# Second edge table widened to 512-byte rows, with its records and addresses sharing one SBUF tensor and a smaller sentinel prefill

A Trainium2 kernel in raw Bass, reviewed for correctness before it was run.

## The reference

~~~python
import numpy as np
import jax
import jax.numpy as jnp
def _softmax(x, axis=-1):
    return jax.nn.softmax(x, axis=axis)
def _gelu(x):
    return jax.nn.gelu(x, approximate=True)
def _silu(x):
    return jax.nn.silu(x)
def _sigmoid(x):
    return jax.nn.sigmoid(x)
def _layernorm(x, axis=-1, eps=1e-05):
    m = jnp.mean(x, axis=axis, keepdims=True)
    v = jnp.var(x, axis=axis, keepdims=True)
    return (x - m) / jnp.sqrt(v + eps)
def _scatter_add(tgt, idx, src, axis=0):
    return tgt.at[idx].add(src)
def _segment_sum(src, seg, n):
    return jax.ops.segment_sum(src, seg, n)
kernel_name = 'mk_gnn_ffn_d2_gnn_r8_ff85ed'
def setup_inputs(seed: int=0):
    np.random.seed(seed)
    _w = jnp.asarray
    def _rec_inputs():
        import jax
        import jax.numpy as jnp
        _gk = jax.random.key(seed)
        x = -0.0003713 + 1 * jax.random.normal(jax.random.fold_in(_gk, 1), (6250, 256), jnp.float32)
        src = jax.random.randint(jax.random.fold_in(_gk, 2), (100000,), 0, 6250, jnp.int32)
        dst = jax.random.randint(jax.random.fold_in(_gk, 3), (100000,), 0, 6250, jnp.int32)
        _o = jnp.argsort(dst, stable=True)
        src = src[_o]
        dst = dst[_o]
        edge_weight = jax.random.uniform(jax.random.fold_in(_gk, 13), (100000,), jnp.float32, 0.0, 0.03125)
        return (x, src, dst, edge_weight)
    x, src, dst, edge_weight = _rec_inputs()
    def _L0_gnn_setup():
        import jax, jax.numpy as jnp
        import numpy as np
        N = 6250
        E = 200000
        D = 256
        H = 256
        EPS = 1e-05
        def _gnn_layer(x, row, col, W, b, g, beta):
            n = x.shape[0]
            neigh = x[col]
            agg = jax.ops.segment_sum(neigh, row, num_segments=n)
            deg = jax.ops.segment_sum(jnp.ones((row.shape[0],), x.dtype), row, num_segments=n)
            deg = jnp.maximum(deg, 1.0)[:, None]
            h = (x + agg / deg) @ W.T + b
            mu = jnp.mean(h, axis=-1, keepdims=True)
            var = jnp.mean(jnp.square(h - mu), axis=-1, keepdims=True)
            hn = (h - mu) * jax.lax.rsqrt(var + EPS) * g + beta
            return jax.nn.silu(hn)
        key = jax.random.key(seed)
        ks = jax.random.split(key, 12)
        x = jax.random.normal(ks[0], (N, D), dtype=jnp.float32)
        edge_index = jax.random.randint(ks[1], (2, E), 0, N, dtype=jnp.int32)
        s0 = 1.0 / np.sqrt(D)
        s1 = 1.0 / np.sqrt(H)
        W0 = jax.random.uniform(ks[2], (H, D), jnp.float32, -s0, s0)
        b0 = jax.random.uniform(ks[3], (H,), jnp.float32, -s0, s0)
        g0 = jnp.ones((H,), jnp.float32)
        beta0 = jnp.zeros((H,), jnp.float32)
        W1 = jax.random.uniform(ks[4], (H, H), jnp.float32, -s1, s1)
        b1 = jax.random.uniform(ks[5], (H,), jnp.float32, -s1, s1)
        g1 = jnp.ones((H,), jnp.float32)
        beta1 = jnp.zeros((H,), jnp.float32)
        return {'x': x, 'edge_index': edge_index, 'W0': W0, 'b0': b0, 'g0': g0, 'beta0': beta0, 'W1': W1, 'b1': b1, 'g1': g1, 'beta1': beta1}
    _L0_gnn_all = _L0_gnn_setup()
    _L0_gnn_in = {k: v for k, v in _L0_gnn_all.items() if k in ('W0', 'b0', 'g0', 'beta0', 'W1', 'b1', 'g1', 'beta1')}
    del _L0_gnn_all
    def _L0_ffn_setup():
        import jax, jax.numpy as jnp
        import numpy as np
        TOP_K = 2
        LN_EPS = 1e-05
        key = jax.random.key(seed)
        ks = jax.random.split(key, 8)
        B, S, D, E, H = (16, 1024, 256, 8, 1024)
        x = jax.random.normal(ks[0], (B, S, D), dtype=jnp.float32)
        Wr = jax.random.normal(ks[1], (D, E), dtype=jnp.float32) * 0.1
        br = jnp.zeros((E,), dtype=jnp.float32)
        ln_g = jnp.ones((E, D), dtype=jnp.float32)
        ln_b = jnp.zeros((E, D), dtype=jnp.float32)
        W1 = jax.random.normal(ks[2], (E, D, H), dtype=jnp.float32) * (1.0 / np.sqrt(D))
        b1 = jnp.zeros((E, H), dtype=jnp.float32)
        W2 = jax.random.normal(ks[3], (E, H, D), dtype=jnp.float32) * (1.0 / np.sqrt(H))
        b2 = jnp.zeros((E, D), dtype=jnp.float32)
        return {'x': x, 'Wr': Wr, 'br': br, 'ln_g': ln_g, 'ln_b': ln_b, 'W1': W1, 'b1': b1, 'W2': W2, 'b2': b2}
    _L0_ffn_all = _L0_ffn_setup()
    _L0_ffn_in = {k: v for k, v in _L0_ffn_all.items() if k in ('Wr', 'br', 'ln_g', 'ln_b', 'W1', 'b1', 'W2', 'b2')}
    del _L0_ffn_all
    def _L1_gnn_setup():
        import jax, jax.numpy as jnp
        import numpy as np
        N_NODES = 12500
        N_EDGES = 400000
        HIDDEN = 256
        key = jax.random.key(seed)
        ks = jax.random.split(key, 6)
        node_states = jax.random.normal(ks[0], (N_NODES, HIDDEN), dtype=jnp.float32)
        edge_src = jax.random.randint(ks[1], (N_EDGES,), 0, N_NODES, dtype=jnp.int32)
        edge_dst = jax.random.randint(ks[2], (N_EDGES,), 0, N_NODES, dtype=jnp.int32)
        edge_weight = jax.random.uniform(ks[3], (N_EDGES,), dtype=jnp.float32) / 32.0
        scale = 1.0 / np.sqrt(HIDDEN)
        W_self = jax.random.normal(ks[4], (HIDDEN, HIDDEN), dtype=jnp.float32) * scale
        W_msg = jax.random.normal(ks[5], (HIDDEN, HIDDEN), dtype=jnp.float32) * scale
        b_self = jnp.zeros((HIDDEN,), dtype=jnp.float32)
        b_msg = jnp.zeros((HIDDEN,), dtype=jnp.float32)
        ln_gamma = jnp.ones((HIDDEN,), dtype=jnp.float32)
        ln_beta = jnp.zeros((HIDDEN,), dtype=jnp.float32)
        return {'node_states': node_states, 'edge_src': edge_src, 'edge_dst': edge_dst, 'edge_weight': edge_weight, 'W_self': W_self, 'b_self': b_self, 'W_msg': W_msg, 'b_msg': b_msg, 'ln_gamma': ln_gamma, 'ln_beta': ln_beta}
    _L1_gnn_all = _L1_gnn_setup()
    _L1_gnn_in = {k: v for k, v in _L1_gnn_all.items() if k in ('W_self', 'b_self', 'W_msg', 'b_msg', 'ln_gamma', 'ln_beta')}
    del _L1_gnn_all
    def _L1_ffn_setup():
        import jax, jax.numpy as jnp
        import numpy as np
        B, S, D = (8, 512, 256)
        H = 4 * D
        CAPACITY = 0.5
        key = jax.random.key(seed)
        ks = jax.random.split(key, 6)
        x = jax.random.normal(ks[0], (B, S, D), dtype=jnp.float32)
        attention_mask = jnp.zeros((B, 1, 1, S), dtype=jnp.float32)
        wr = jax.random.normal(ks[1], (D, 1), dtype=jnp.float32) * 0.02
        br = jnp.zeros((1,), dtype=jnp.float32)
        w1 = jax.random.normal(ks[2], (D, H), dtype=jnp.float32) * 0.02
        b1 = jnp.zeros((H,), dtype=jnp.float32)
        w2 = jax.random.normal(ks[3], (H, D), dtype=jnp.float32) * 0.02
        b2 = jnp.zeros((D,), dtype=jnp.float32)
        return {'x': x, 'attention_mask': attention_mask, 'wr': wr, 'br': br, 'w1': w1, 'b1': b1, 'w2': w2, 'b2': b2}
    _L1_ffn_all = _L1_ffn_setup()
    _L1_ffn_in = {k: v for k, v in _L1_ffn_all.items() if k in ('attention_mask', 'wr', 'br', 'w1', 'b1', 'w2', 'b2')}
    del _L1_ffn_all
    return {'x': x, 'src': src, 'dst': dst, 'edge_weight': edge_weight, 'L0_gnn_W0': _L0_gnn_in['W0'], 'L0_gnn_b0': _L0_gnn_in['b0'], 'L0_gnn_g0': _L0_gnn_in['g0'], 'L0_gnn_beta0': _L0_gnn_in['beta0'], 'L0_gnn_W1': _L0_gnn_in['W1'], 'L0_gnn_b1': _L0_gnn_in['b1'], 'L0_gnn_g1': _L0_gnn_in['g1'], 'L0_gnn_beta1': _L0_gnn_in['beta1'], 'L0_ffn_Wr': _L0_ffn_in['Wr'], 'L0_ffn_br': _L0_ffn_in['br'], 'L0_ffn_ln_g': _L0_ffn_in['ln_g'], 'L0_ffn_ln_b': _L0_ffn_in['ln_b'], 'L0_ffn_W1': _L0_ffn_in['W1'], 'L0_ffn_b1': _L0_ffn_in['b1'], 'L0_ffn_W2': _L0_ffn_in['W2'], 'L0_ffn_b2': _L0_ffn_in['b2'], 'L1_gnn_W_self': _L1_gnn_in['W_self'], 'L1_gnn_b_self': _L1_gnn_in['b_self'], 'L1_gnn_W_msg': _L1_gnn_in['W_msg'], 'L1_gnn_b_msg': _L1_gnn_in['b_msg'], 'L1_gnn_ln_gamma': _L1_gnn_in['ln_gamma'], 'L1_gnn_ln_beta': _L1_gnn_in['ln_beta'], 'L1_ffn_attention_mask': _L1_ffn_in['attention_mask'], 'L1_ffn_wr': _L1_ffn_in['wr'], 'L1_ffn_br': _L1_ffn_in['br'], 'L1_ffn_w1': _L1_ffn_in['w1'], 'L1_ffn_b1': _L1_ffn_in['b1'], 'L1_ffn_w2': _L1_ffn_in['w2'], 'L1_ffn_b2': _L1_ffn_in['b2']}
def reference(x, src, dst, edge_weight, L0_gnn_W0, L0_gnn_b0, L0_gnn_g0, L0_gnn_beta0, L0_gnn_W1, L0_gnn_b1, L0_gnn_g1, L0_gnn_beta1, L0_ffn_Wr, L0_ffn_br, L0_ffn_ln_g, L0_ffn_ln_b, L0_ffn_W1, L0_ffn_b1, L0_ffn_W2, L0_ffn_b2, L1_gnn_W_self, L1_gnn_b_self, L1_gnn_W_msg, L1_gnn_b_msg, L1_gnn_ln_gamma, L1_gnn_ln_beta, L1_ffn_attention_mask, L1_ffn_wr, L1_ffn_br, L1_ffn_w1, L1_ffn_b1, L1_ffn_w2, L1_ffn_b2):
    import jax
    import jax.numpy as jnp
    def _L0_gnn_ref(x, edge_index, W0, b0, g0, beta0, W1, b1, g1, beta1):
        import jax, jax.numpy as jnp
        import numpy as np
        N = 6250
        E = 200000
        D = 256
        H = 256
        EPS = 1e-05
        def _gnn_layer(x, row, col, W, b, g, beta):
            n = x.shape[0]
            neigh = x[col]
            agg = jax.ops.segment_sum(neigh, row, num_segments=n)
            deg = jax.ops.segment_sum(jnp.ones((row.shape[0],), x.dtype), row, num_segments=n)
            deg = jnp.maximum(deg, 1.0)[:, None]
            h = (x + agg / deg) @ W.T + b
            mu = jnp.mean(h, axis=-1, keepdims=True)
            var = jnp.mean(jnp.square(h - mu), axis=-1, keepdims=True)
            hn = (h - mu) * jax.lax.rsqrt(var + EPS) * g + beta
            return jax.nn.silu(hn)
        row, col = (edge_index[0], edge_index[1])
        x = _gnn_layer(x, row, col, W0, b0, g0, beta0)
        x = _gnn_layer(x, row, col, W1, b1, g1, beta1)
        return x
    def _L0_ffn_ref(x, Wr, br, ln_g, ln_b, W1, b1, W2, b2):
        import jax, jax.numpy as jnp
        import numpy as np
        TOP_K = 2
        LN_EPS = 1e-05
        B, S, D = x.shape
        N = B * S
        xt = x.reshape(N, D)
        logits = xt @ Wr + br
        probs = jax.nn.softmax(logits, axis=-1)
        top_p, top_idx = jax.lax.top_k(probs, TOP_K)
        weights = top_p / top_p.sum(axis=-1, keepdims=True)
        mu = xt.mean(axis=-1, keepdims=True)
        var = ((xt - mu) ** 2).mean(axis=-1, keepdims=True)
        xn = (xt - mu) * jax.lax.rsqrt(var + LN_EPS)
        xe = xn[None, :, :] * ln_g[:, None, :] + ln_b[:, None, :]
        h = jax.nn.gelu(jnp.einsum('end,edh->enh', xe, W1) + b1[:, None, :], approximate=False)
        y = jnp.einsum('enh,ehd->end', h, W2) + b2[:, None, :]
        y_tok = jnp.transpose(y, (1, 0, 2))
        sel = jnp.take_along_axis(y_tok, top_idx[:, :, None], axis=1)
        out = (weights[:, :, None] * sel).sum(axis=1)
        return out.reshape(B, S, D)
    def _L1_gnn_ref(node_states, edge_src, edge_dst, edge_weight, W_self, b_self, W_msg, b_msg, ln_gamma, ln_beta):
        import jax, jax.numpy as jnp
        import numpy as np
        N_NODES = 12500
        N_EDGES = 400000
        HIDDEN = 256
        n = node_states.shape[0]
        gathered = edge_weight[:, None] * node_states[edge_src]
        aggregate = jax.ops.segment_sum(gathered, edge_dst, num_segments=n)
        updated = node_states @ W_self.T + b_self + aggregate @ W_msg.T + b_msg
        mean = jnp.mean(updated, axis=-1, keepdims=True)
        var = jnp.var(updated, axis=-1, keepdims=True)
        normed = (updated - mean) * jax.lax.rsqrt(var + 1e-05) * ln_gamma + ln_beta
        return jax.nn.gelu(normed, approximate=False)
    def _L1_ffn_ref(x, attention_mask, wr, br, w1, b1, w2, b2):
        import jax, jax.numpy as jnp
        import numpy as np
        B, S, D = (8, 512, 256)
        H = 4 * D
        CAPACITY = 0.5
        b, s, d = x.shape
        weights = (jnp.einsum('bsd,do->bso', x, wr) + br)[..., 0]
        k = max(1, int(CAPACITY * s))
        kk = k - 1 if k > 1 else 1
        _, idx = jax.lax.top_k(weights, k)
        sel_idx = idx[:, :kk]
        sel = jnp.take_along_axis(x, sel_idx[:, :, None], axis=1)
        h = jax.nn.gelu(jnp.einsum('bkd,dh->bkh', sel, w1) + b1)
        y = jnp.einsum('bkh,hd->bkd', h, w2) + b2
        w_sel = jnp.take_along_axis(weights, sel_idx, axis=1)
        y = y * w_sel[..., None]
        batch_idx = jnp.arange(b)[:, None]
        processed = jnp.zeros_like(x).at[batch_idx, sel_idx].set(y)
        return processed + x
    edge_index = jnp.stack([src, dst])
    x = x + _L0_gnn_ref(_layernorm(x, axis=-1), edge_index, L0_gnn_W0, L0_gnn_b0, L0_gnn_g0, L0_gnn_beta0, L0_gnn_W1, L0_gnn_b1, L0_gnn_g1, L0_gnn_beta1)
    x = x + _L0_ffn_ref(_layernorm(x, axis=-1)[None], L0_ffn_Wr, L0_ffn_br, L0_ffn_ln_g, L0_ffn_ln_b, L0_ffn_W1, L0_ffn_b1, L0_ffn_W2, L0_ffn_b2)[0]
    x = x + _L1_gnn_ref(_layernorm(x, axis=-1), src, dst, edge_weight, L1_gnn_W_self, L1_gnn_b_self, L1_gnn_W_msg, L1_gnn_b_msg, L1_gnn_ln_gamma, L1_gnn_ln_beta)
    x = x + _L1_ffn_ref(_layernorm(x, axis=-1)[None], L1_ffn_attention_mask, L1_ffn_wr, L1_ffn_br, L1_ffn_w1, L1_ffn_b1, L1_ffn_w2, L1_ffn_b2)[0]
    return x
_drawn_inputs = setup_inputs
def setup_inputs(seed=0):
    import zlib
    import numpy as np
    out = dict(_drawn_inputs(seed))
    spreads = {'L0_gnn_g0': (1.0, 0.2),
     'L0_gnn_beta0': (0.0, 0.1),
     'L0_gnn_g1': (1.0, 0.2),
     'L0_gnn_beta1': (0.0, 0.1),
     'L0_ffn_br': (0.0, 0.1),
     'L0_ffn_ln_g': (1.0, 0.2),
     'L0_ffn_ln_b': (0.0, 0.1),
     'L0_ffn_b1': (0.0, 0.1),
     'L0_ffn_b2': (0.0, 0.1),
     'L1_gnn_b_self': (0.0, 0.1),
     'L1_gnn_b_msg': (0.0, 0.1),
     'L1_gnn_ln_gamma': (1.0, 0.2),
     'L1_gnn_ln_beta': (0.0, 0.1),
     'L1_ffn_b1': (0.0, 0.8),
     'L1_ffn_b2': (0.0, 0.8)}
    factors = {'edge_weight': 3.339, 'L1_ffn_wr': 5.769, 'L1_ffn_w1': 7.031, 'L1_ffn_w2': 6.492}
    for name, (base, spread) in spreads.items():
        noise = np.random.default_rng([zlib.crc32(name.encode()), seed]).standard_normal(out[name].shape)
        drawn = base * np.exp(spread * noise) if base else spread * noise
        out[name] = jnp.asarray(drawn.astype(out[name].dtype))
    for name, factor in factors.items():
        out[name] = (out[name] * factor).astype(out[name].dtype)
    return out
~~~

## The kernel before

This version passed the check below.

Parts that the change does not touch are left out, as marked.

~~~python
from contextlib import ExitStack
import numpy as np
import concourse.bass as bass
from concourse import mybir
ALU = mybir.AluOpType
ACT = mybir.ActivationFunctionType
AX = mybir.AxisListType.X
F32 = mybir.dt.float32
BF16 = mybir.dt.bfloat16
F16 = mybir.dt.float16
U16 = mybir.dt.uint16
I32 = mybir.dt.int32
P = 128
N = 6250
D = 256
KB = D // P
H = 1024
HB = H // P
NT = -(-N // P)
LAST = N - (NT - 1) * P
E = 100000
EC = 784
EROWS = E // EC
ETAIL = E - EROWS * EC
EU = 7
GROUPS = 4
SU = GROUPS * EU
HALF, QUARTERS = 4, 4
CH = EC
PLAN = HALF * QUARTERS
PIECES = -(-(E // P + NT) // (2 * PLAN)) * 2 * PLAN
QW = CH
BLOCK = 112
BLOCKS = CH // BLOCK
SE = 7
FLYING = 7
SENT = 392
PLACED = EC - SENT
MID = EC // 2
EVEN = EROWS // 16 * 16
KEYBITS = 13
NONE = P
LOWBITS = 9
LOW = 1 << LOWBITS
EX = 8
TOP = 2
FT = 256
MOE_TILES = (TOP * N + EX * (FT - 1)) // FT
KEEP = N // 2 - 1
MOD_TILES = -(-KEEP // FT)
MOD_COLS = MOD_TILES * FT // P
EPS = 1e-5
ROUNDS, WAYS = 4, 15
U = 7
STEPS = NT // U
TWICE = 64 + NT
assert CH % SU == 0 and CH * P >= E and BLOCKS * BLOCK == CH and BLOCK < P and CH < 1 << 10
assert PLACED == MID and PLACED % U == 0
assert STEPS * U == NT and MOE_TILES % 2 == 0
class Chain:
    def __init__(self, eng, sem):
        self.eng, self.sem, self.n, self.base = eng, sem, 0, 0
    def done(self, ins):
# ... lines 64 to 75 left out
def gate(eng, sem, value, passed):
    eng.wait_ge(sem, value)
    eng.sem_inc(passed, 1)
def rows(dram, t, n=P):
    return dram[t * P:t * P + n, :]
def tiles(dram, a, b):
    return dram[a * P:b * P, :].rearrange("(t p) d -> p t d", p=P)
class Program:
    def __init__(self, nc, ctx):
        self.nc, self.ctx, self.names, self.stage = nc, ctx, 0, ""
    def sb(self, name, shape, dt=F32, ctx=None):
        return (ctx or self.ctx).enter_context(self.nc.sbuf_tensor(self.stage + name, shape, dt))
    def ps(self, name, shape, ctx):
        return ctx.enter_context(self.nc.psum_tensor(self.stage + name, shape, F32))
    def sem(self, name, ctx):
        return self.nc.alloc_semaphore(self.stage + name)
def sort_edges_and_normalize(p, io, dram):
    nc = p.nc
    with ExitStack() as ctx:
        key = [p.sb(f"key{k}", [P, EC], I32, ctx) for k in range(2)]
        weight = p.edge_weight[:, 0:EC]
        win_i = p.sb("win_i", [P, EC], I32, ctx)
        win = p.sb("win", [P, EC], F16, ctx)
        mask = p.sb("mask", [P, U, EC], F16, ctx)
        ones_row = p.plan[:, 0:MID // 2].bitcast(F16)
        pos = p.sb("pos", [P, EC], F32, ctx)
        pos_i = p.sb("pos_i", [P, EC], I32, ctx)
        lane = p.sb("lane", [P, EC], I32, ctx)
        local = p.sb("local_sh", [P, EC], I32, ctx)
        addr = [p.sb("addr0", [P, EC], I32, ctx), p.addr1]
        rec = [p.sb("rec0", [P, EC], I32, ctx)[:], p.rec1[:, :, 0]]
        running, base_i = pos_i[:].bitcast(F32), lane
        before = p.sb("before16", [P, P], F16, ctx)
        before_twice = p.plan[0:NT, MID // 2:MID // 2 + TWICE].bitcast(F32)
        strip = p.sb("strip", [P, NT - 1 + TWICE], F16, ctx)
        chosen = p.sb("chosen", [TWICE, NT], F16, ctx)
        total = p.sb("total", [P, 4], F32, ctx)
        full, start = (total[:, k:k + 1] for k in range(1, 3))
        room = p.acc[:].rearrange("p t d -> p (t d)")
        fill = room[:, 0:2 * QW].bitcast(I32)
        zero = room[:, 2 * QW:2 * QW + 4 * D]
        wload = room[:, 2 * QW + 4 * D:2 * QW + 4 * D + 4 * KB * D].rearrange("p (k b d) -> p k b d", k=4, b=KB)
        xb = p.xb
        norm = RowNorm(p, ctx, p.norm_end)
        spare = p.sb("spare", [P, 2 * U + 1], F32, ctx)
        used = 2 * QW + 4 * D + 4 * KB * D
        hot = room[:, used:used + U * (CH + 3 * P) // 2].bitcast(F16).rearrange("p (b c) -> p b c", b=U)
        used += U * (CH + 3 * P) // 2
        base = room[:, used:used + EC // 2].bitcast(F16)
        used += EC // 2
        edge_col, edge_lane = (p.edge_weight[:, k * PLACED:(k + 1) * PLACED] for k in range(2))
        edge_high, edge_low = (p.edge_row[:, k * PLACED:(k + 1) * PLACED].bitcast(F32) for k in range(2))
# ... lines 128 to 133 left out
        s_const, s_keys0, s_keys1, s_keyfill = s("s_const"), s("s_keys0"), s("s_keys1"), s("s_keyfill")
        s_dve, s_addr, s_fill, s_prefill = s("s_dve"), s("s_addr"), s("s_fill"), s("s_prefill")
        s_zero, s_xpad, s_x, s_xnout = s("s_zero"), s("s_xpad"), s("s_x"), s("s_xnout")
        scatter = Scatter(p, ctx, dram["table0"], addr[0], rec[0].unsqueeze(2))
# ... lines 138 to 150 left out
        AHEAD = 2
        @block.gpsimd
        def _(pool):
# ... lines 154 to 170 left out
            nc.gpsimd.iota(p.node_no[:], [[P, NT]], base=0, channel_multiplier=1,
                           allow_small_or_imprecise_dtypes=True).then_inc(s_const, 1)
            pool.wait_ge(s_prefill, 32)
            pool.wait_ge(s_addr, 1)
            scatter.run(pool, 0, SENT)
# ... lines 176 to 197 left out
        @block.sync
        def _(sp):
            def load(out, source, sem):
                for a, b in ((0, EVEN), (EVEN, EROWS)):
                    sp.dma_start(out[a:b, :], source[a * EC:b * EC].rearrange("(p c) -> p c", c=EC)).then_inc(sem, 16)
                sp.dma_start(out[EROWS:EROWS + 1, 0:ETAIL],
                             source[EROWS * EC:E].rearrange("(a c) -> a c", a=1)).then_inc(sem, 16)
            sp.wait_ge(s_keyfill, 1)
            load(key[0], io["src"], s_keys0)
            sp.wait_ge(s_keyfill, 2)
            load(key[1], io["dst"], s_keys1)
            sp.wait_ge(s_keyfill, 3)
            load(weight, io["edge_weight"], s_keys1)
            sp.wait_ge(s_fill, 1)
            sp.dma_start(dram["table0"].rearrange("(p q) a -> p (q a)", p=P), fill[:, 0:QW]).then_inc(s_prefill, 16)
            sp.dma_start(dram["table1"].rearrange("(p q) a -> p (q a)", p=P), fill[:, :]).then_inc(s_prefill, 16)
            sp.wait_ge(s_xpad, 1)
            sp.dma_start(xb[:, 0:NT - 1, :], tiles(io["x"], 0, NT - 1)).then_inc(s_x, 16)
            sp.dma_start(xb[0:LAST, NT - 1, :], rows(io["x"], NT - 1, LAST)).then_inc(s_x, 16)
            sp.wait_ge(s_zero, 1)
            zeros = 0
            for name in ("moe_in", "moe_out"):
                flat = dram[name].rearrange("(g r) d -> g (r d)", r=4)
                total = flat.shape[0]
                first = 0 if name.endswith("in") else total - P // 4
                for g in range(first, total, P):
                    n = min(P, total - g)
                    sp.dma_start(flat[g:g + n, :], zero[0:n, :]).then_inc(s_zero, 16)
                    zeros += 1
            send_steps(sp, norm.made(), dram["xn"], xb, s_xnout)
            sp.wait_ge(s_xnout, 16 * STEPS)
            small = 0
# ... lines 230 to 236 left out
        def _(pe):
            def place(slot, start=False, stop=False):
                for part in range(2):
                    for half in range(2):
# ... lines 241 to 300 left out
        def _(dve):
            c = Chain(dve, s_dve)
            M = TWICE
            def count(k):
# ... lines 305 to 311 left out
                for half in range(2):
                    cols = slice(half * MID, (half + 1) * MID)
                    c.link(nc.vector.tensor_tensor_scan(running[0:M, cols], ones_row[0:M, :], counted[0:M, half, 0:MID],
                                                        running[0:M, MID - 1:MID] if half else 0.0, ALU.mult, ALU.add))
                nc.vector.tensor_copy(full[0:M, :], running[0:M, EC - 1:EC]).then_inc(s_full, 1)
                dve.wait_ge(s_full, k + 1)
                c.done(nc.vector.tensor_tensor(running[0:M, :].rearrange("p (a c) -> p a c", a=2),
# ... lines 319 to 366 left out
            for k in range(2):
                nc.vector.memset(key[k][:], (NT + 14) * P).then_inc(s_keyfill, 1)
            nc.vector.memset(weight, 0.0).then_inc(s_keyfill, 1)
            nc.vector.memset(fill, NONE << KEYBITS).then_inc(s_fill, 1)
            nc.vector.memset(xb[:, NT - 1, :], 0.0).then_inc(s_xpad, 1)
            nc.vector.memset(zero, 0.0).then_inc(s_zero, 1)
# ... lines 373 to 381 left out
            for k in range(U):
                nc.vector.memset(spare[:, k:k + 1], 0.0).then_inc(s_counted, 1)
                nc.vector.memset(spare[:, U + k:U + k + 1], 0.0).then_inc(s_placed, 1)
            nc.vector.memset(spare[:, 2 * U:2 * U + 1], 0.0).then_inc(s_pos, 1)
            dve.wait_ge(s_const, 3)
            c.done(nc.vector.tensor_copy(before[:], p.before[:]))
            for a in (0, M - NT):
                c.done(nc.vector.tensor_copy(before_twice[:, a:a + NT], p.before[0:NT, 0:NT]))
            c.done(nc.vector.tensor_copy(chosen[0:NT, :], p.ident[0:NT, 0:NT]))
            c.done(nc.vector.tensor_scalar(chosen[M - NT:M, :], p.ident[M - NT:M, M - NT:M], float(LOW), None, ALU.mult))
            c.settle()
            nc.vector.memset(spare[:, 0:1], 0.0).then_inc(s_tools, 1)
            dve.wait_ge(s_keys0, 48)
            tile_numbers(0)
            count(0)
            dve.wait_ge(s_keys1, 96)
            c.done(nc.vector.tensor_copy(p.rec1[:].bitcast(F32)[:, :, 1], weight))
            c.link(nc.vector.tensor_tensor(rec[0], local[:], key[1][:], ALU.bitwise_or))
            rank(0)
            part = slice(0, SENT)
            places(part)
            address(0, part)
            rank(1)
            part = slice(SENT, EC)
            places(part)
            c.done(nc.vector.tensor_copy(edge_lane, lane[:, part]))
            c.done(nc.vector.tensor_copy(edge_col, win_i[:, part]))
            c.link(nc.vector.tensor_single_scalar(pos_i[:, part], rec[0][:, part], LOWBITS, ALU.arith_shift_right))
            c.done(nc.vector.tensor_single_scalar(lane[:, part], rec[0][:, part], LOW - 1, ALU.bitwise_and))
            c.done(nc.vector.tensor_scalar(edge_high, pos_i[:, part], -float(NONE << (KEYBITS - LOWBITS)), None, ALU.add))
            c.settle()
            c.link(nc.vector.tensor_copy(edge_low, lane[:, part]))
            tile_numbers(1)
            c.link(nc.vector.tensor_tensor(rec[1], local[:], key[0][:], ALU.bitwise_or))
            count(1)
            rank(2)
            places(slice(0, EC))
            address(1, slice(0, EC))
            dve.wait_ge(s_const, 6)
            dve.wait_ge(s_x, 32)
# ... lines 422 to 448 left out
class RowNorm:
    def __init__(self, p, ctx, room=None):
        self.p = p
        tag = f"n{p.names}"
# ... lines 453 to 459 left out
        self.s_shift, self.s_by_dve, self.s_by_act = (p.sem(tag + x, ctx) for x in ("s_shift", "s_by_dve", "s_by_act"))
    def take(self, row, t):
        return self.p.nc.vector.bn_stats(self.stats[:, bass.ds(t, 1), :].rearrange("p a s -> p (a s)"), row)
    def finish(self, dve, c, part=0, t=slice(0, NT), shift=False):
        v, st = self.p.nc.vector, self.stats[:, t, :]
        mean, half, var, rstd = (x[:, t] for x in (self.mean, self.half, self.var, self.rstd))
# ... lines 466 to 485 left out
    BY_DVE = 4
# ... lines 487 to 507 left out
def flat(ap):
    return ap.rearrange("p a d -> p (a d)")
def send_steps(sp, made, dram, buf, sem):
    with sp.Fori(0, STEPS) as i:
        for counted, per in made:
# ... lines 513 to 515 left out
class Binning:
    def __init__(self, p, ctx, bins, chunks):
        self.p, self.bins, self.chunks = p, bins, chunks
        tag = f"b{p.names}"
# ... lines 520 to 551 left out
    def starts(self, dve, c, k, shift, chunk):
# ... lines 553 to 569 left out
        c.link(nc.vector.tensor_tensor(self.start[:], self.start[:], self.cum[:], ALU.add))
    def table(self, dve, c, k, row):
        p, nc, B, M = self.p, self.p.nc, self.bins, self.chunks
        dve.wait_ge(self.s_cum, k + 1)
# ... lines 574 to 582 left out
def sum_over_edges(p, source, order, weighted, table, own=None, centre=()):
    nc, v = p.nc, p.nc.vector
    with ExitStack() as ctx:
# ... lines 586 to 616 left out
        if table is not None:
# ... lines 618 to 631 left out
            spot = onehot[:].rearrange("p k m -> p (k m)")
            local_i = spot[:, 0:CH].bitcast(I32)
            ended, counts, groups = (spot[0:NT, a:a + n] for a, n in
                                     ((CH, PIECES), (CH + PIECES, P), (CH + PIECES + P, CH // EU)))
            row_i = room[0:1, at:at + PIECES].bitcast(I32)
            at += PIECES
            cell, cell_i = p.sb("cell", [P, 5], F32, ctx), p.sb("cell_i", [P, 2], I32, ctx)
            s_raw, s_dve, s_table, s_dense, s_ended, s_started, s_tiles, s_turned, s_kept_flip, s_low, s_high = (
                s("u_" + x) for x in ("s_raw", "s_dve", "s_table", "s_dense", "s_ended", "s_started", "s_tiles", "s_turned",
                                      "s_kept_flip", "s_low", "s_high"))
            s_pick, s_picked, s_plan, s_placed, s_zeroed = (
                s("u_" + x) for x in ("s_pick", "s_picked", "s_plan", "s_placed", "s_zeroed"))
            early = 2 * fields * CH
            parts = [(0, 512), (512, PIECES)]
            count_row = banks[1][0:1, PIECES - 512:PIECES - 512 + CH // EU]
        block = ctx.enter_context(nc.Block())
        STEP = 2 * PLAN
        STEPE = PIECES // STEP
        PER = STEP // HALF
        assert STEPE > NT // 2
        def over_steps(eng, step):
            if own is None:
                with eng.Fori(0, STEPE) as i:
                    step(i, 0)
            else:
                with eng.Fori(0, NT // 2) as i:
                    step(i, 2)
                for i in range(NT // 2, STEPE):
                    step(i, NT % 2 if i == NT // 2 else 0)
        @block.sync
        def _(sp):
            if table is not None:
                sp.dma_start(raw, table.rearrange("(p q) a -> p q a", p=P)).then_inc(s_raw, 16)
                sp.wait_ge(s_plan, 3)
            def step(i):
                _, used = nc.values_load_multi_w_load_instructions(
                    freed[:, bass.ds(GROUPS * i, GROUPS)], (mybir.EngineType.SP,), min_val=0, max_val=PIECES // HALF,
                    skip_runtime_bounds_check_because="the table counts groups of four pieces, from one up")
                for h in range(GROUPS):
                    if not (isinstance(i, int) and h < 2):
                        sp.wait_ge(s_sum, at_least_one(sp, used[h], PIECES // HALF))
                        sp.sem_inc(s_free, 1)
                    gate(sp, s_got[h], 16 * EU * i + 16 * EU, s_landed)
            step(0)
            with sp.Fori(1, CH // SU) as i:
                step(i)
        @block.scalar
        def _(act):
            if table is not None:
                for k in range(fields):
                    act.wait_ge(s_turned, k + 1)
                    for a, n, bank in ((0, 512, 6), (512, BLOCKS * P - 512, 7)):
# ... lines 684 to 733 left out
        def _(pe):
            if table is not None:
# ... lines 736 to 739 left out
                def turn(k):
# ... lines 741 to 743 left out
                    last.then_inc(s_turned, 1)
                pe.wait_ge(s_dense, fields)
                turn(0)
                pe.wait_ge(s_started, 2)
# ... lines 748 to 810 left out
        def _(dve):
            def unpack(c):
                dve.wait_ge(s_raw, 16)
                whole = p.edge_local[:, 0:CH]
                if not weighted:
                    c.link(v.tensor_tensor(whole, whole, raw[:, :, 0], ALU.add))
                    c.link(v.tensor_copy(raw[:, :, 0], whole))
                v.tensor_single_scalar(p.edge_row[:], raw[:, :, 0], (1 << KEYBITS) - 1, ALU.bitwise_and).then_inc(s_table, 1)
                c.link(v.tensor_single_scalar(local_i, raw[:, :, 0], KEYBITS, ALU.arith_shift_right))
                v.tensor_copy(dense[0], local_i).then_inc(s_dense, 1)
                if weighted:
                    v.tensor_copy(dense[1], raw[:, :, 1].bitcast(F32)).then_inc(s_dense, 1)
            def ends_of_tiles(c):
                whole, at_start, at_end = cell[0:NT, 0:2], cell[0:NT, 2:3], cell[0:NT, 3:4]
# ... lines 825 to 909 left out
            for k in range(QUARTERS):
                build(k, k * HALF, k + 1)
            v.memset(spare[:, 0:2], 0.0).then_inc(s_added[HALF - 1], 1)
            if table is None:
                v.memset(p.acc[:], 0.0).then_inc(s_added[HALF - 1], 1)
            else:
                v.memset(spare[:, 2:4], 0.0).then_inc(s_added[HALF - 1], 1)
                dve.wait_ge(s_zeroed, 3)
            with dve.Fori(0, PIECES // PLAN) as g:
# ... lines 919 to 933 left out
BANK = [0, 1, 2, 0, 1, 2, 3]
class Project:
    def __init__(self, p, ctx, rhs, cols, put, take, then):
        self.p, self.rhs, self.cols, self.put, self.take, self.then = p, rhs, cols, put, take, then
        n = len(rhs)
# ... lines 939 to 953 left out
    PUT, FLIP = 4, 2
    def dve(self, dve, c):
# ... lines 956 to 960 left out
        for k in range(3):
            p.nc.vector.memset(self.spare[:, k:k + 1], 0.0).then_inc(self.s_taken, 1)
        for t in range(self.PUT):
            put(t, t)
# ... lines 965 to 1002 left out
            last.then_inc(self.s_out, 1)
        self.steps(pe, tile)
    def act(self, act):
        nc, n = self.p.nc, len(self.rhs)
        for k in range(3):
            nc.scalar.activation(self.spare[:, 3 + k:4 + k], self.p.eps[:], ACT.Copy).then_inc(self.s_copied, 1)
        def tile(t, u, more):
            act.wait_ge(self.s_flip, t + 1)
            nc.scalar.activation(self.flip[:, u, :], self.ps_flip[BANK[u]][:, 0:n * D], ACT.Copy).then_inc(self.s_copied, 1)
        self.steps(act, tile)
def last_index(pool, value):
    register = pool.alloc_register()
    pool.reg_mov(register, value)
    return register
class Scatter:
    def __init__(self, p, ctx, table, addr, rec):
        self.p, self.table, self.addr, self.rec = p, table, addr, rec
        self.s_sent = [p.sem(f"sc_s_sent{h}", ctx) for h in range(FLYING)]
    def run(self, pool, first, end):
        sent, limit = [0] * FLYING, last_index(pool, P * QW - 1)
        for c in range(first, end):
            h = (c - first) // SE % FLYING
            if (c - first) % SE == 0 and sent[h]:
                pool.wait_ge(self.s_sent[h], sent[h])
            sent[h] += 16
            pool.indirect_dma_start(self.table, bass.IndirectOffsetOnAxis(ap=self.addr[:, c:c + 1], axis=0),
                                    self.rec[:, c, :], None, bounds_check=limit,
                                    oob_is_err=False).then_inc(self.s_sent[h], 16)
        for h in range(FLYING):
            pool.wait_ge(self.s_sent[h], sent[h])
FEW, MOST = 72, 168
def second_scatter(p, ctx):
    return Scatter(p, ctx, p.table1, p.addr1, p.rec1)
BANKS, FLIPS, PUTS = 4, 2, 4
SCALE_LAG, ACTIVE_LAG, SUM_LAG = 9, 10, 12
def gnn_dense(p, wk, mean_of_edges, row_bias, gamma, beta, func, residual, copy, scatters, left=None, shift=True):
    nc, v = p.nc, p.nc.vector
    with ExitStack() as ctx:
        deg, std = p.sb("g_deg", [P, NT], F32, ctx), p.sb("g_std", [P, NT], F32, ctx)
        norm2 = left or RowNorm(p, ctx)
        flip, scaled = p.sb("g_flip", [P, U, D], F32, ctx), p.sb("g_scaled", [P, U, D], F32, ctx)
        assert D == 16 * 16
        squares = p.sb("g_squares", [P, 2, D], F32, ctx)
        mixed = p.sb("g_mixed", [P, U, D], F32, ctx) if mean_of_edges else None
        if residual is not None:
            active, old = p.sb("g_active", [P, U, D], F32, ctx), p.sb("g_old", [P, U, D], F32, ctx)
        ps_flip = [p.ps(f"g_psflip{i}", [P, 512], ctx) for i in range(BANKS)]
        ps_out = [p.ps(f"g_psout{i}", [P, 512], ctx) for i in range(BANKS)]
# ... lines 1051 to 1059 left out
        def group(g):
            return slice(U * g, U * g + U)
        def at_step(n, lag):
            return 0 <= n - lag < NT
        @block.tensor
        def _(pe):
# ... lines 1066 to 1190 left out
def route_to_experts(p):
    nc, v = p.nc, p.nc.vector
    with ExitStack() as outer:
        logits = p.sb("r_logits", [P, NT, EX], F32, outer)
        with ExitStack() as ctx:
# ... lines 1196 to 1242 left out
            def _(dve):
# ... lines 1244 to 1255 left out
                c.settle()
                v.tensor_tensor(base[:], wide(norm.shift[:]), across(ps_out[3][:, 0:EX]), ALU.mult).then_inc(s_base, 1)
                dve.wait_ge(s_base, 1)
                c.link(v.tensor_tensor(base[:], base[:], across(p.br[:]), ALU.add))
# ... lines 1260 to 1267 left out
        with ExitStack() as ctx:
# ... lines 1269 to 1277 left out
            block = ctx.enter_context(nc.Block())
            def wide(ap):
                return ap.unsqueeze(2).to_broadcast([P, NT, EX])
            @block.tensor
# ... lines 1282 to 1335 left out
def dispatch(p, into, places, choices):
    nc = p.nc
    with ExitStack() as ctx:
# ... lines 1339 to 1348 left out
        def _(pool):
            limit = last_index(pool, places - 1)
            for t in range(NT):
# ... lines 1352 to 1356 left out
                for k in range(choices):
                    pool.indirect_dma_start(into[0:places, :], bass.IndirectOffsetOnAxis(ap=p.place_i[:, k, t:t + 1], axis=0),
                                            p.xb[:, t, :], None, bounds_check=limit,
                                            oob_is_err=False).then_inc(s_sent, 16)
            pool.wait_ge(s_sent, 16 * choices * NT)
def combine(p, source, choices, share, norm, sent, normed):
# ... lines 1363 to 1410 left out
def ffn(p, source, result, count, weights, experts, func, scatters):
    nc, v = p.nc, p.nc.vector
    W1, W2, b1, b2 = weights
    with ExitStack() as ctx:
# ... lines 1415 to 1440 left out
        UPS = HB // 2
# ... lines 1442 to 1452 left out
        def _(sp):
# ... lines 1454 to 1486 left out
            if experts:
                (third,) = plan(2, 1)
                gate(sp, s_up, UPS, s_seen)
                load_w1(0, *third)
            def tile(t, k, uses, left):
                if left > 4:
                    sp.wait_ge(s_flip, t + 3)
# ... lines 1494 to 1511 left out
        def _(pe):
            def flip(t, k, uses):
# ... lines 1514 to 1518 left out
                last.then_inc(s_flip, 1)
            def up(t, k, uses, j, first=False):
                wk = k if experts else 0
                if j == 0:
# ... lines 1523 to 1548 left out
            for j in range(HB):
                up(0, 0, 0, j, first=True)
            def tile(t, k, uses, left):
                if left > 2:
                    flip(t + 2, k, uses + 1)
# ... lines 1554 to 1561 left out
        def _(act):
            def tile(t, k, uses, left):
                if experts:
                    e = expert(act, t)
# ... lines 1566 to 1572 left out
        def _(dve):
# ... lines 1574 to 1586 left out
            evacuate(1, 1, 0)
            def tile(t, k, uses, left):
                if left > 2:
                    evacuate(t + 2, k, uses + 1)
# ... lines 1591 to 1603 left out
def modulate_half(p, pair, out, wr, weights):
    nc, v = p.nc, p.nc.vector
    with ExitStack() as outer:
# ... lines 1607 to 1611 left out
        with ExitStack() as ctx:
# ... lines 1613 to 1620 left out
            def _(dve):
                for t in range(NT):
# ... lines 1623 to 1625 left out
                    v.scalar_tensor_tensor(out=junk[:], in0=p.xb[:, t, :], scalar=1.0, in1=wr, op0=ALU.mult, op1=ALU.mult,
                                           accum_out=weight[:, t:t + 1]).then_inc(s_dots, 1)
                dve.wait_ge(s_dots, NT)
                v.tensor_scalar(weight, weight, p.mod_br[:, 0:1], None, ALU.add).then_inc(s_dots, 1)
                dve.wait_ge(s_dots, NT + 1)
            @block.gpsimd
# ... lines 1632 to 1650 left out
                sp.dma_start(rows(out, NT - 1, LAST), p.acc[0:LAST, NT - 1, 0:D]).then_inc(s_kept, 16)
        with ExitStack() as ctx:
            bits, sign, part = (p.sb("h_" + n, [P, NT], I32, ctx) for n in ("bits", "sign", "part"))
            high, low, hit, above, tie, ties, sel, ones, past, scan, carry = (
                p.sb("h_" + n, [P, NT], F32, ctx)
                for n in ("high", "low", "hit", "above", "tie", "ties", "sel", "ones", "past", "scan", "carry"))
            cell = p.sb("h_cell", [P, 12], F32, ctx)
            many = p.sb("h_many", [P, WAYS, NT], F32, ctx)
            nums, enough, steps_up = (p.sb("h_" + n, [P, WAYS], F32, ctx)
                                              for n in ("nums", "enough", "steps_up"))
            ps_n = p.ps("h_ps_n", [P, 512], ctx)
            s_dve, s_n, s_sum, s_hot, s_found = (p.sem("h2_" + n, ctx) for n in ("s_dve", "s_n", "s_sum", "s_hot", "s_found"))
            pad, found = p.sb("h_pad", [P, MOD_COLS], F32, ctx), p.sb("h_found", [P, 5, MOD_COLS], F32, ctx)
            five = p.sb("h_five", [P, NT, 5], BF16, ctx)
            lane_hot, column_hot = p.sb("h_lane_hot", [P, NT, P], BF16, ctx), p.sb("h_column_hot", [P, NT, MOD_COLS], BF16, ctx)
            size, spare = U * 5 * MOD_COLS, p.rec1[:].rearrange("p c f -> p (c f)").bitcast(BF16)
            old = p.wT[:].rearrange("p w b d -> p (w b d)").bitcast(BF16)
            carried = [(old[:, size * i:size * i + size] if i < 4 else spare[:, size * (i - 4):size * (i - 3)]).rearrange(
                "p (t f c) -> p t f c", t=U, f=5) for i in range(STEPS)]
            ps_found = p.ps("h_ps_found", [P, 512], ctx)
            block = ctx.enter_context(nc.Block())
            at, num, goal, over, start = (cell[:, k:k + 1] for k in range(5))
            @block.tensor
            def _(pe):
                for r in range(2):
                    for n in range(ROUNDS):
                        pe.wait_ge(s_n, (ROUNDS + 1) * r + n + 1)
                        nc.tensor.matmul(ps_n[:, 0:WAYS], p.ones[:], nums[:], start=True, stop=True).then_inc(s_sum, 1)
                    pe.wait_ge(s_n, (ROUNDS + 1) * (r + 1))
                    nc.tensor.matmul(ps_n[:, 0:1], p.ones[:], num, start=True, stop=True).then_inc(s_sum, 1)
                pe.wait_ge(s_n, 2 * ROUNDS + 3)
# ... lines 1682 to 1685 left out
                for t in range(NT):
                    if t % U == 0:
                        pe.wait_ge(s_hot, t // U + 1)
                    mm = nc.tensor.matmul(ps_found[:, 0:5 * MOD_COLS], lane_hot[:, t, :],
                                          carried[t // U][:, t % U, :, :].rearrange("p f c -> p (f c)"),
                                          start=(t == 0), stop=(t == NT - 1))
# ... lines 1692 to 1697 left out
            def _(dve):
# ... lines 1699 to 1776 left out
                for i in range(STEPS):
# ... lines 1778 to 1783 left out
                    v.tensor_tensor(carried[i], column_hot[:, t, :].unsqueeze(2).to_broadcast([P, U, 5, MOD_COLS]),
                                    five[:, t, :].unsqueeze(3).to_broadcast([P, U, 5, MOD_COLS]), ALU.mult).then_inc(s_hot, 1)
                dve.wait_ge(s_found, 1)
                c.link(v.tensor_copy(found[:].rearrange("p f c -> p (f c)"), ps_found[:, 0:5 * MOD_COLS]))
# ... lines 1788 to 1796 left out
        with ExitStack() as ctx:
# ... lines 1798 to 1812 left out
            UPS = HB // 2
            @block.gpsimd
            def _(pool):
# ... lines 1816 to 1821 left out
                for t in range(MOD_TILES):
                    pool.wait_ge(s_done, 2 * t + 2)
                    for blk in range(2):
                        pool.indirect_dma_start(out, bass.IndirectOffsetOnAxis(ap=home[:, 2 * t + blk:2 * t + blk + 1], axis=0),
                                                held(t)[:, blk, 1, :], None, bounds_check=limit,
                                                oob_is_err=False).then_inc(s_sent, 16)
                pool.wait_ge(s_sent, 32 * MOD_TILES)
            @block.tensor
# ... lines 1830 to 1895 left out
                        v.tensor_tensor(y[:, t % 2, blk, :], ps_y[t % 2][:, blk, :], b2, ALU.add).then_inc(s_y, 1)
                    for blk in range(2):
                        base = held(t)[:, blk, 1, :]
                        dve.wait_ge(s_y, 2 * t + blk + 1)
                        v.scalar_tensor_tensor(out=base, in0=y[:, t % 2, blk, :], scalar=share[:, 2 * t + blk:2 * t + blk + 1],
                                               in1=base, op0=ALU.mult, op1=ALU.add).then_inc(s_done, 1)
INS = ["x", "src", "dst", "edge_weight", "L0_gnn_W0", "L0_gnn_b0", "L0_gnn_g0", "L0_gnn_beta0", "L0_gnn_W1",
       "L0_gnn_b1", "L0_gnn_g1", "L0_gnn_beta1", "L0_ffn_Wr", "L0_ffn_br", "L0_ffn_ln_g", "L0_ffn_ln_b",
       "L0_ffn_W1", "L0_ffn_b1", "L0_ffn_W2", "L0_ffn_b2", "L1_gnn_W_self", "L1_gnn_b_self", "L1_gnn_W_msg",
       "L1_gnn_b_msg", "L1_gnn_ln_gamma", "L1_gnn_ln_beta", "L1_ffn_wr", "L1_ffn_br", "L1_ffn_w1", "L1_ffn_b1",
       "L1_ffn_w2", "L1_ffn_b2"]
def columns(ap):
    return ap.rearrange("(b p) -> p b", p=P)
def build(nc, io, out):
    dram = {name: nc.dram_tensor(name, shape, dt).ap() for name, shape, dt in (
        ("table0", (P * QW, 1), I32), ("table1", (P * QW, 2), I32), ("xn", (NT * P, D), F32),
        ("h1", (NT * P, D), F32), ("x2", (NT * P, D), F32),
        ("moe_in", (MOE_TILES * FT, D), F32), ("moe_out", (MOE_TILES * FT + P, D), F32),
        ("pair", (NT * P, 2 * D), F32))}
    with ExitStack() as ctx:
        p = Program(nc, ctx)
        p.ident, p.before, p.upto, p.ones, p.iota = (p.sb(n, [P, P]) for n in ("ident", "before", "upto", "ones", "iota"))
        p.chunk_no, p.part_no, p.node_no = p.sb("chunk_no", [P, PIECES]), p.sb("part_no", [P, 1]), p.sb("node_no", [P, NT])
        p.eps = p.sb("eps", [P, 1])
        p.acc, p.xb = p.sb("acc", [P, NT, D + 1]), p.sb("xb", [P, NT, D])
        p.edge_row = p.sb("edge_row", [P, CH], I32)
        p.edge_local, p.edge_weight = (p.sb(n, [P, PIECES + PLAN]) for n in ("edge_local", "edge_weight"))
        p.addr1, p.rec1 = p.sb("addr1", [P, EC], I32), p.sb("rec1", [P, EC, 2], I32)
        p.place_i, p.share = p.sb("place_i", [P, TOP, NT], I32), p.sb("share", [P, TOP, NT])
        p.wT, p.Wr = p.sb("wT", [P, 4, KB, D]), p.sb("Wr", [P, KB, EX])
        p.br, p.mod_br = p.sb("br", [P, EX]), p.sb("mod_br", [P, 1])
        p.ln_g, p.ln_b = p.sb("ln_g", [P, KB, EX]), p.sb("ln_b", [P, KB, EX])
        p.moe_b1, p.moe_b2, p.mod_b1 = p.sb("moe_b1", [P, EX, HB]), p.sb("moe_b2", [P, EX, D]), p.sb("mod_b1", [P, HB])
        row_params = {name: p.sb("row_" + name, [P, D]) for name in
                      ("L0_gnn_b0", "L0_gnn_b1", "L1_gnn_b_self", "L1_gnn_b_msg", "L0_gnn_g0", "L0_gnn_g1",
                       "L1_gnn_ln_gamma", "L0_gnn_beta0", "L0_gnn_beta1", "L1_gnn_ln_beta", "L1_ffn_b2", "L1_ffn_wr")}
        p.tile_of = [p.sb("tile_of", [1, PIECES], I32)]
        p.plan, p.bounds = p.sb("plan", [P, PIECES // PLAN * (PLAN + QUARTERS) + CH // EU], I32), p.sb("bounds", [P, 2, 2])
        p.tile_plan = p.tile_of[0][0:1, 0:2 * MOE_TILES].rearrange("a (t v) -> a t v", v=2)
        p.norm_in, p.norm_out, p.norm_end = RowNorm(p, ctx), RowNorm(p, ctx), RowNorm(p, ctx)
        p.table1 = dram["table1"]
        p.small = [(p.Wr[:], io["L0_ffn_Wr"].rearrange("(b p) e -> p b e", p=P)),
                   (p.br[:], io["L0_ffn_br"].partition_broadcast(P)),
                   (p.mod_br[:], io["L1_ffn_br"].partition_broadcast(P)),
                   (p.mod_b1[:], columns(io["L1_ffn_b1"]))]
        for e in range(EX):
            p.small += [(p.ln_g[:, :, e], columns(io["L0_ffn_ln_g"][e, :])),
                        (p.ln_b[:, :, e], columns(io["L0_ffn_ln_b"][e, :])),
                        (p.moe_b1[:, e, :], columns(io["L0_ffn_b1"][e, :])),
                        (p.moe_b2[:, e, :], io["L0_ffn_b2"][e, :].partition_broadcast(P))]
        for name, row in row_params.items():
            source = io[name].rearrange("d a -> (d a)") if name == "L1_ffn_wr" else io[name]
            p.small.append((row[:], source.partition_broadcast(P)))
        def stage(name, make, *args):
            p.stage = name + "_"
            with nc.cleanup_on_exit():
                make(p, *args)
        stage("sort", sort_edges_and_normalize, io, dram)
        centre = [p.wT[:, k, kb, :] for k in range(4) for kb in range(KB)]
        centre += [row_params[name][:] for name in ("L0_gnn_b0", "L0_gnn_b1", "L1_gnn_b_self", "L1_gnn_b_msg")]
# ... lines 1956 to 1973 left out
def kernel(**inputs):
# ... lines 1975 to 1978 left out
    for name in INS:
        a = np.ascontiguousarray(inputs[name])
        arrays[f"in_{name}"] = a
        io[name] = nc.dram_tensor(f"in_{name}", a.shape, mybir.dt.from_np(a.dtype), kind="ExternalInput").ap()
    out = nc.dram_tensor("out", (N, D), F32, kind="ExternalOutput").ap()
# ... lines 1984 to 1987 left out
~~~

## The change

The second edge scatter writes 8-byte records, which are far below the size at which a DMA write runs at line rate. The change gives `table1` rows of `WIDE` = 128 words, so each scattered record is a 512-byte write of which only the first two words matter. `rec1` and `addr1` become views of one tensor `sent1`, so the wide source slice of the last columns stays inside an allocation. The sentinel prefill of `table1` is cut to the rows beyond the `E` real edges, and the reader takes only `0:fields` of each row.

~~~diff
--- before.py
+++ after.py
@@ -38,8 +38,9 @@
 PLACED = EC - SENT
 MID = EC // 2
 EVEN = EROWS // 16 * 16
 KEYBITS = 13
+WIDE = 128
 NONE = P
 LOWBITS = 9
 LOW = 1 << LOWBITS
 EX = 8
@@ -101,9 +102,9 @@
         pos = p.sb("pos", [P, EC], F32, ctx)
         pos_i = p.sb("pos_i", [P, EC], I32, ctx)
         lane = p.sb("lane", [P, EC], I32, ctx)
         local = p.sb("local_sh", [P, EC], I32, ctx)
-        addr = [p.sb("addr0", [P, EC], I32, ctx), p.addr1]
+        addr = [p.sb("addr0", [P, EC], I32, ctx)[:], p.addr1]
         rec = [p.sb("rec0", [P, EC], I32, ctx)[:], p.rec1[:, :, 0]]
         running, base_i = pos_i[:].bitcast(F32), lane
         before = p.sb("before16", [P, P], F16, ctx)
         before_twice = p.plan[0:NT, MID // 2:MID // 2 + TWICE].bitcast(F32)
@@ -209,9 +210,11 @@
             sp.wait_ge(s_keyfill, 3)
             load(weight, io["edge_weight"], s_keys1)
             sp.wait_ge(s_fill, 1)
             sp.dma_start(dram["table0"].rearrange("(p q) a -> p (q a)", p=P), fill[:, 0:QW]).then_inc(s_prefill, 16)
-            sp.dma_start(dram["table1"].rearrange("(p q) a -> p (q a)", p=P), fill[:, :]).then_inc(s_prefill, 16)
+            left = P * QW - E
+            sp.dma_start(dram["table1"][E:, 0:2].rearrange("(p r) a -> p r a", r=4),
+                         fill[0:left // 4, 0:8].rearrange("p (r a) -> p r a", a=2)).then_inc(s_prefill, 16)
             sp.wait_ge(s_xpad, 1)
             sp.dma_start(xb[:, 0:NT - 1, :], tiles(io["x"], 0, NT - 1)).then_inc(s_x, 16)
             sp.dma_start(xb[0:LAST, NT - 1, :], rows(io["x"], NT - 1, LAST)).then_inc(s_x, 16)
             sp.wait_ge(s_zero, 1)
@@ -394,9 +397,9 @@
             dve.wait_ge(s_keys0, 48)
             tile_numbers(0)
             count(0)
             dve.wait_ge(s_keys1, 96)
-            c.done(nc.vector.tensor_copy(p.rec1[:].bitcast(F32)[:, :, 1], weight))
+            c.done(nc.vector.tensor_copy(p.rec1.bitcast(F32)[:, :, 1], weight))
             c.link(nc.vector.tensor_tensor(rec[0], local[:], key[1][:], ALU.bitwise_or))
             rank(0)
             part = slice(0, SENT)
             places(part)
@@ -660,9 +663,9 @@
                     step(i, NT % 2 if i == NT // 2 else 0)
         @block.sync
         def _(sp):
             if table is not None:
-                sp.dma_start(raw, table.rearrange("(p q) a -> p q a", p=P)).then_inc(s_raw, 16)
+                sp.dma_start(raw, table.rearrange("(p q) a -> p q a", p=P)[:, :, 0:fields]).then_inc(s_raw, 16)
                 sp.wait_ge(s_plan, 3)
             def step(i):
                 _, used = nc.values_load_multi_w_load_instructions(
                     freed[:, bass.ds(GROUPS * i, GROUPS)], (mybir.EngineType.SP,), min_val=0, max_val=PIECES // HALF,
@@ -1014,26 +1017,29 @@
     register = pool.alloc_register()
     pool.reg_mov(register, value)
     return register
 class Scatter:
-    def __init__(self, p, ctx, table, addr, rec):
+    def __init__(self, p, ctx, table, addr, rec, wide=False):
+        self.wide = wide
         self.p, self.table, self.addr, self.rec = p, table, addr, rec
         self.s_sent = [p.sem(f"sc_s_sent{h}", ctx) for h in range(FLYING)]
+    def row(self, c):
+        return self.rec[:, 2 * c:2 * c + WIDE] if self.wide else self.rec[:, c, :]
     def run(self, pool, first, end):
         sent, limit = [0] * FLYING, last_index(pool, P * QW - 1)
         for c in range(first, end):
             h = (c - first) // SE % FLYING
             if (c - first) % SE == 0 and sent[h]:
                 pool.wait_ge(self.s_sent[h], sent[h])
             sent[h] += 16
             pool.indirect_dma_start(self.table, bass.IndirectOffsetOnAxis(ap=self.addr[:, c:c + 1], axis=0),
-                                    self.rec[:, c, :], None, bounds_check=limit,
+                                    self.row(c), None, bounds_check=limit,
                                     oob_is_err=False).then_inc(self.s_sent[h], 16)
         for h in range(FLYING):
             pool.wait_ge(self.s_sent[h], sent[h])
 FEW, MOST = 72, 168
 def second_scatter(p, ctx):
-    return Scatter(p, ctx, p.table1, p.addr1, p.rec1)
+    return Scatter(p, ctx, p.table1, p.addr1, p.sent1, True)
 BANKS, FLIPS, PUTS = 4, 2, 4
 SCALE_LAG, ACTIVE_LAG, SUM_LAG = 9, 10, 12
 def gnn_dense(p, wk, mean_of_edges, row_bias, gamma, beta, func, residual, copy, scatters, left=None, shift=True):
     nc, v = p.nc, p.nc.vector
@@ -1662,9 +1668,9 @@
             s_dve, s_n, s_sum, s_hot, s_found = (p.sem("h2_" + n, ctx) for n in ("s_dve", "s_n", "s_sum", "s_hot", "s_found"))
             pad, found = p.sb("h_pad", [P, MOD_COLS], F32, ctx), p.sb("h_found", [P, 5, MOD_COLS], F32, ctx)
             five = p.sb("h_five", [P, NT, 5], BF16, ctx)
             lane_hot, column_hot = p.sb("h_lane_hot", [P, NT, P], BF16, ctx), p.sb("h_column_hot", [P, NT, MOD_COLS], BF16, ctx)
-            size, spare = U * 5 * MOD_COLS, p.rec1[:].rearrange("p c f -> p (c f)").bitcast(BF16)
+            size, spare = U * 5 * MOD_COLS, p.rec1.rearrange("p c f -> p (c f)").bitcast(BF16)
             old = p.wT[:].rearrange("p w b d -> p (w b d)").bitcast(BF16)
             carried = [(old[:, size * i:size * i + size] if i < 4 else spare[:, size * (i - 4):size * (i - 3)]).rearrange(
                 "p (t f c) -> p t f c", t=U, f=5) for i in range(STEPS)]
             ps_found = p.ps("h_ps_found", [P, 512], ctx)
@@ -1907,9 +1913,9 @@
 def columns(ap):
     return ap.rearrange("(b p) -> p b", p=P)
 def build(nc, io, out):
     dram = {name: nc.dram_tensor(name, shape, dt).ap() for name, shape, dt in (
-        ("table0", (P * QW, 1), I32), ("table1", (P * QW, 2), I32), ("xn", (NT * P, D), F32),
+        ("table0", (P * QW, 1), I32), ("table1", (P * QW, WIDE), I32), ("xn", (NT * P, D), F32),
         ("h1", (NT * P, D), F32), ("x2", (NT * P, D), F32),
         ("moe_in", (MOE_TILES * FT, D), F32), ("moe_out", (MOE_TILES * FT + P, D), F32),
         ("pair", (NT * P, 2 * D), F32))}
     with ExitStack() as ctx:
@@ -1919,9 +1925,10 @@
         p.eps = p.sb("eps", [P, 1])
         p.acc, p.xb = p.sb("acc", [P, NT, D + 1]), p.sb("xb", [P, NT, D])
         p.edge_row = p.sb("edge_row", [P, CH], I32)
         p.edge_local, p.edge_weight = (p.sb(n, [P, PIECES + PLAN]) for n in ("edge_local", "edge_weight"))
-        p.addr1, p.rec1 = p.sb("addr1", [P, EC], I32), p.sb("rec1", [P, EC, 2], I32)
+        p.sent1 = p.sb("sent1", [P, 3 * EC], I32)[:]
+        p.rec1, p.addr1 = p.sent1[:, 0:2 * EC].rearrange("p (c f) -> p c f", f=2), p.sent1[:, 2 * EC:]
         p.place_i, p.share = p.sb("place_i", [P, TOP, NT], I32), p.sb("share", [P, TOP, NT])
         p.wT, p.Wr = p.sb("wT", [P, 4, KB, D]), p.sb("Wr", [P, KB, EX])
         p.br, p.mod_br = p.sb("br", [P, EX]), p.sb("mod_br", [P, 1])
         p.ln_g, p.ln_b = p.sb("ln_g", [P, KB, EX]), p.sb("ln_b", [P, KB, EX])
~~~

## The check

The check is the build for the chip, then a run in the instruction-level simulator with its race detector on. The run must end, and the outputs must be finite and agree with the reference within bounds. The ways it can end:

A. it passes
B. a data race: two accesses to the same memory (SBUF, PSUM or DRAM) that nothing orders, a PSUM bank conflict among them
C. a semaphore race: a wait that different increments can meet, or an increment or clear that is not ordered with a wait and can change what the wait sees
D. deadlock or hang: instructions wait on each other for ever, whether the build finds the cycle, the simulator stops, or the run times out
E. NaN or inf turns up in an output or on the way
F. wrong values: finite, but they differ from the reference by more than the check allows
G. a read of memory that was never written or still holds another tile's data, or an access out of bounds
H. the build refuses the kernel: no space, an operand or instruction that the hardware rules do not allow, or a check of the builder such as low-precision accumulation
I. the chip stops the program with an error

## The review, before the run

**Source slices of the wide scatter.** `self.rec[:, 2 * c:2 * c + WIDE]` reaches at most 2·783 + 128 = 1694 words, and `sent1` has 3·784 = 2352. For c above 720 the slice runs into `addr1`. `address(1, slice(0, EC))` fills `addr1` in the sort stage, and both fields of `rec1` are also written there. The visible sort-stage Pool code runs only the first scatter; the second is handed to later stages. The source is therefore written and stable, and word 2c is still the record of column c.

**Destination.** Each real edge has its own row, so the 512-byte writes do not overlap. `limit` stays P·QW − 1 in rows. The Trainium skill's DMA page says writes under 512 B cost a read-modify-write, so the aim is sound.

**Views.** Both `addr` entries are now APs. `p.rec1.bitcast(F32)` keeps the element size. The bf16 view in `modulate_half` is a contiguous 1568-word slice, like the existing `p.plan[:, 0:MID // 2].bitcast(F16)`. SBUF use is unchanged at 3·EC words.

**Table load.** The load becomes 8-byte runs, 100352 / 16 = 6272 data descriptors per engine, far below 65,535. It assumes `fields` is 1 or 2, which fits `if weighted: ... dense[1]`.

**Semaphores.** There are still two prefill DMAs, so `pool.wait_ge(s_prefill, 32)` holds. The scatter's increments and waits are unchanged.

**Prefill shape.** `left` = 100352 − 100000 = 352, and 352 / 4 = 88. The destination is [88, 4, 2] and the source `fill[0:88, 0:8]` matches.

**Prefill rows (least trusted).** The old code put the sentinel `NONE << KEYBITS` in every row. The new code covers only `dram["table1"][E:, 0:2]`. That is right only if sorted position s sits in table row s.

The reader shows otherwise. `table.rearrange("(p q) a -> p q a", p=P)` puts row p·784 + q at partition p, column q. `p.edge_row` is taken from `raw` without a transpose. A column is gathered as 128 edges over the partitions and then contracted by a one-hot. A column must therefore hold consecutive sorted edges, or it would touch nearly all 49 tiles.

`PIECES` is built from `E // P + NT` = 781 + 49 = 830, which also means chunks of 128 consecutive edges. The separate `edge_lane` and `edge_col` agree. So s goes to row (s mod 128)·784 + s // 128.

100000 = 781·128 + 32. If the padding edges are dropped, as the need for a sentinel implies, the rows left without a record are:
- column 781 on partitions 32 to 127;
- columns 782 and 783 on every partition.

Rows `[E:]` are instead partition 127, columns 432 to 783, since 127·784 = 99568. Of the 352 rows that need the sentinel, only three are prefilled. The other 349 are written by nobody, yet `sp.dma_start(raw, ...)` reads every row.

**Consequence.** Word 1 of such a row is taken as a weight by `v.tensor_copy(dense[1], raw[:, :, 1].bitcast(F32))`. With NaN fill that is a NaN weight in the last block of 112 columns. It enters the transpose and whatever expands columns into pieces, where a zero selector does not remove a NaN. Word 0 also gives an arbitrary `edge_row` and local index. Only the L1 edge sum uses this weighted table, so the fault should surface there.

**Remaining doubt.** The body of `address` and the handling of padding edges are not shown. If padding records land in those last columns, the hole closes. A non-NaN fill of integer DRAM could also hide it. The simulator may report the unwritten read itself rather than the NaN.

Chances: A 13%, B 4%, C 1%, D 2%, E 43%, F 7%, G 25%, H 4%, I 1%.

Forecast: E.

## The result

The version read memory that it had not written, or went out of bounds.

~~~text
RuntimeError: Attempt to read data for DRAM tensor table1 accessed memory that's partially uninitialized
~~~

## The repair

A later version passed the same check. Against the failing version:

~~~diff
--- before.py
+++ after.py
@@ -205,21 +205,21 @@
                              source[EROWS * EC:E].rearrange("(a c) -> a c", a=1)).then_inc(sem, 16)
             sp.wait_ge(s_keyfill, 1)
             load(key[0], io["src"], s_keys0)
             sp.wait_ge(s_keyfill, 2)
             load(key[1], io["dst"], s_keys1)
             sp.wait_ge(s_keyfill, 3)
             load(weight, io["edge_weight"], s_keys1)
             sp.wait_ge(s_fill, 1)
             sp.dma_start(dram["table0"].rearrange("(p q) a -> p (q a)", p=P), fill[:, 0:QW]).then_inc(s_prefill, 16)
-            left = P * QW - E
-            sp.dma_start(dram["table1"][E:, 0:2].rearrange("(p r) a -> p r a", r=4),
-                         fill[0:left // 4, 0:8].rearrange("p (r a) -> p r a", a=2)).then_inc(s_prefill, 16)
+            last = E // P
+            sp.dma_start(dram["table1"].rearrange("(p q) a -> p q a", p=P)[:, last:, 0:2],
+                         fill[:, 2 * last:].rearrange("p (q a) -> p q a", a=2)).then_inc(s_prefill, 16)
             sp.wait_ge(s_xpad, 1)
             sp.dma_start(xb[:, 0:NT - 1, :], tiles(io["x"], 0, NT - 1)).then_inc(s_x, 16)
             sp.dma_start(xb[0:LAST, NT - 1, :], rows(io["x"], NT - 1, LAST)).then_inc(s_x, 16)
             sp.wait_ge(s_zero, 1)
             zeros = 0
             for name in ("moe_in", "moe_out"):
                 flat = dram[name].rearrange("(g r) d -> g (r d)", r=4)
                 total = flat.shape[0]
                 first = 0 if name.endswith("in") else total - P // 4
~~~

## Why

**The fault.** The change replaced a prefill of every `table1` row with a prefill of a few rows, and picked the wrong ones:

`sp.dma_start(dram["table1"][E:, 0:2].rearrange("(p r) a -> p r a", r=4), ...)`

The slice `[E:]` treats the row number as the sorted position of the edge. The table is laid out differently. Its reader splits the row number as `table.rearrange("(p q) a -> p q a", p=P)`, so row p·784 + q is partition p, column q. Consecutive sorted edges run down the 128 partitions of one column, so position s lies in row (s mod 128)·784 + s // 128.

**The arithmetic.** There are P·QW = 128·784 = 100352 rows and 100000 edges, which leaves 352 rows without a record. Since 100000 = 781·128 + 32, these are column 781 on partitions 32 to 127 (96 rows) and columns 782 and 783 on all partitions (256 rows).

The failing prefill wrote rows 100000 to 100351. As 127·784 = 99568, these are columns 432 to 783 of partition 127. Only columns 781, 782 and 783 of that partition are among the 352. By this count 349 rows were written by neither the prefill nor the scatter.

**The order of events.** The sort stage prefills the wrong rows. The second scatter later fills the 100000 rows of real edges. Then the load in `sum_over_edges`, `sp.dma_start(raw, table.rearrange("(p q) a -> p q a", p=P)[:, :, 0:fields])`, takes the first words of every row. It is the only visible read of a table. It meets the unwritten rows, and the tool stops with "Attempt to read data for DRAM tensor table1 accessed memory that's partially uninitialized".

**The repair.** `last = E // P` is 781. The new destination, `dram["table1"].rearrange("(p q) a -> p q a", p=P)[:, last:, 0:2]`, is columns 781 to 783 of every partition, 384 rows, in the reader's own layout. The source `fill[:, 2 * last:]` is words 1562 to 1567, which are 3·2 words per partition and match.

The 384 rows contain all 352 that need a sentinel. The other 32, column 781 on partitions 0 to 31, receive real records from the scatter in a later stage.

This cures the fault rather than silencing the check. The rows now hold `NONE << KEYBITS`, whose local index 128 names no lane, as they did before the change. The count on `s_prefill` is unchanged.

The repair touches nothing else. The wide rows, `sent1`, the 128-word source slices and the `0:fields` load stand as they were and passed, so none of them caused the failure.

**Not settled.** The message names the tensor, not the reading instruction. The body of `address` is not shown, so the row formula rests on the reader's layout and on the repaired version passing. The count of 349 was not printed by any tool.

## On a chip

Yes, most likely: nothing in the visible code writes those rows, so the kernel would take whatever word 0 holds as an edge's source row and local index and whatever word 1 holds as its weight. If the leftover word 1 is a NaN, it can go into a node's sum, since a zero selector does not remove a NaN; finite leftovers could hide it. This rests on the code (`unpack` and the sentinel) and was not run on a chip.

## The review in hindsight

The review named the cause: the `[E:]` prefill, the row formula and the 349 uncovered rows, all of which fit the repair. It chose E where the result is G.

The step that went wrong is under "Consequence". It follows word 1 into `v.tensor_copy(dense[1], raw[:, :, 1].bitcast(F32))` and on to a NaN, and ranks that above the read itself. For a tool that refuses such a read, as the message shows this one does, the order of the code speaks against this. `sp.dma_start(raw, ...)` is the first visible instruction to read the unwritten rows, and `unpack` starts only after `dve.wait_ge(s_raw, 16)`, so a checker that refuses unwritten DRAM stops before any weight exists. The review said the simulator "may report the unwritten read itself" but gave that only 25%.

The step that found the cause was refusing to take the sorted position for the row number. It used `"(p q) a -> p q a"` and `E // P + NT` to recover the layout, although the address computation was not visible.

## What to carry to other kernels

When a full prefill is cut down to the part that later writes do not cover, derive the uncovered set from the writer's address formula and the reader's view, and express the new prefill in that same view. A tail that is contiguous in logical order need not be contiguous in memory. Count the uncovered rows and intersect them with the prefilled ones; matching totals, 352 and 352 here, prove nothing. When DRAM rows turn out to be unwritten, weigh the first instruction that reads them as a point of failure in its own right, as it was here, ahead of any NaN further on.
